# A change to a kernel

A Trainium2 kernel in raw Bass. Each change is traced through the code before it is run; then its result is given, and at the end why.

## The inputs

From the reference program:

~~~python
kernel_name = 'mk_macaron_d2_jaxref_r4_c1d1af'
~~~

The reference program's inputs, by name, type and shape:

~~~text
L0_attn_x: float32 [8, 1024, 256]
L0_attn_Wqkv_w: float32 [768, 256]
L0_attn_Wqkv_b: float32 [768]
L0_attn_out_w: float32 [256, 256]
L0_attn_out_b: float32 [256]
L0_attn_gamma_raw: float32 [16]
L0_ffn_w_gate: float32 [704, 256]
L0_ffn_w_up: float32 [704, 256]
L0_ffn_w_down: float32 [256, 704]
L1_attn_w_q: float32 [256, 256]
L1_attn_w_k: float32 [256, 256]
L1_attn_w_v: float32 [256, 256]
L1_attn_w_o: float32 [256, 256]
L1_attn_gate: float32 [16]
L1_attn_memories: float32 [4, 16, 16, 16]
L1_attn_memory_norms: float32 [4, 16, 16]
L1_ffn_W1: float32 [1024, 256]
L1_ffn_b1: float32 [1024]
L1_ffn_W2: float32 [256, 1024]
L1_ffn_b2: float32 [256]
~~~

## The kernel

This version passes the check below. Parts that the changes do not touch are left out, as marked.

~~~python
from contextlib import ExitStack
import concourse.bass as bass
from concourse import mybir
P = 128
D = 256
NT = 64
NS = 16
NF = 704
NG = 2 * NF
FF = 1024
EPS_LN = 1e-5
EPS_A = 1e-6
# ... lines 13 to 16 left out
R32 = mybir.dt.float32r
ALU = mybir.AluOpType
ACT = mybir.ActivationFunctionType
AX = mybir.AxisListType.X
def macaron(nc, x, wgu, wd, wqkv, bqkv, bv, wo0, bo0, gam, w1, b1, w2, b2, aw, awo, gate, mem, mnorm, cst, out):
    pwd = nc.dram_tensor("pw_scratch", [16, 256], F32, kind="Internal").ap()
    top = ExitStack()
    with top:
        def sb(stack, name, shape, dt=F32):
            return stack.enter_context(nc.sbuf_tensor(name, shape, dt))
        def sem(name):
            return top.enter_context(nc.semaphore("s_" + name))
        PSA = top.enter_context(nc.psum_tensor("ps", [P, 4096], F32))
        PS = [PSA[:, 512 * i:512 * i + 512] for i in range(8)]
# ... lines 31 to 39 left out
        X = sb(top, "X", [P, NT, D])
        ident = sb(top, "ident", [P, P])
        tri = sb(top, "tri", [P, P])
        par = sb(top, "par", [P, 2])
        ones = sb(top, "ones", [P, P])
# ... lines 45 to 49 left out
        rs = [sb(top, f"rs{i}", [P, 4]) for i in range(2)]
        nb = [sb(top, f"nb{i}", [P, 4]) for i in range(2)]
        XN = sb(top, "XN", [P, 4, D])
        XTH = [sb(top, f"XTH{i}", [P, 2, 512], R32) for i in range(2)]
        XTL = [sb(top, f"XTL{i}", [P, 2, 512], R32) for i in range(2)]
        xf = XN[:, :, :].rearrange("p j d -> p (j d)")
        lay0 = ExitStack()
# ... lines 57 to 67 stand in the diff
        HX = [sb(f0, f"fHX{i}", [P, NF]) for i in range(2)]
        sc = [sb(f0, f"fsc{i}", [P, 44]) for i in range(3)]
        sn = sb(f0, "fsn", [P, 44])
        rc = [sb(f0, f"frc{i}", [P, 44]) for i in range(2)]
        HT = [sb(f0, f"fHT{i}", [P, 6, P]) for i in range(2)]
        WN = sb(f0, "WN", [P, 11, D])
# ... lines 74 to 79 stand in the diff
        bq = sb(a0, "a0bq", [P, 4])
        bm = sb(a0, "a0bm", [P, 4])
        bvt = sb(a0, "a0bv", [P, D])
        bot = sb(a0, "a0bo", [P, D])
        pw = sb(a0, "a0pw", [16, 256])
        rev = sb(a0, "a0rev", [P, P])
        g1 = sb(a0, "a0g1", [16, 4])
        DT = sb(a0, "a0DT", [P, 2, 4, 64])
        KD = sb(a0, "a0KD", [P, 16])
# ... lines 89 to 100 stand in the diff
        a0tmp = [sb(a0, f"a0tmp{i}", [P, 2, 32]) for i in range(2)]
        a0S = [sb(a0, f"a0S{i}", [P, 2, 32]) for i in range(4)]
# ... lines 103 to 149 stand in the diff
        d_x = [sem(f"d_x{i}") for i in range(NS)]
        s_set = sem("set")
        s_bn, s_ag, s_ve, s_rs, s_nb = sem("bn"), sem("ag"), sem("ve"), sem("rs"), sem("nb")
        s_xn, s_xb, s_xt, s_xh, s_xl = sem("xn"), sem("xb"), sem("xt"), sem("xh"), sem("xl")
        s_xd = sem("xd")
        chunk = lambda F: (F // 16, F % 16)
        def stats(dve, S, i, k):
            F = 16 * S + i
            b = F % 2
            if k < 4:
                if S == 0 and k == 0:
                    dve.wait_ge(d_x[i], 16)
                elif k == 0:
                    dve.wait_ge(s_xd, 64 * (S - 1) + 4 * i + 4)
                t = dve.bn_stats(st[b][:, k, :], X[:, 4 * i + k, :])
                if k == 3:
                    t.then_inc(s_bn, 1)
            else:
                if k == 4:
                    dve.wait_ge(s_bn, F + 1)
                t = dve.bn_aggr(mv[b][:, k - 4, :], st[b][:, k - 4, :])
                if k == 7:
                    t.then_inc(s_ag, 1)
        def spread(pool, S, i):
            F = 16 * S + i
            b = F % 2
            pool.wait_ge(s_ag, F + 1)
            pool.tensor_scalar(ve[b][:, :], mv[b][:, :, 1], EPS_LN, None, ALU.add).then_inc(s_ve, 1)
            pool.wait_ge(s_ve, F + 1)
            pool.tensor_tensor(rs[b][:, :], ve[b][:, :], nhalf[:, :], ALU.pow).then_inc(s_rs, 1)
            pool.wait_ge(s_rs, F + 1)
            pool.tensor_tensor(nb[b][:, :], mv[b][:, :, 0], rs[b][:, :], ALU.mult).then_inc(s_nb, 1)
            pool.wait_ge(s_nb, 2 * F + 1)
            pool.tensor_scalar(nb[b][:, :], nb[b][:, :], -1.0, None, ALU.mult).then_inc(s_nb, 1)
        def norm(act, S, i):
            F = 16 * S + i
            b = F % 2
            act.wait_ge(s_nb, 2 * F + 2)
            if S in (0, 2) and i:
                act.wait_ge(s_qxv, 8 * S + i)
            elif F:
                act.wait_ge(s_xt, 2 * F)
            for j in range(4):
                t = act.activation(XN[:, j, :], X[:, 4 * i + j, :], ACT.Identity,
                                   scale=rs[b][:, j:j + 1], bias=nb[b][:, j:j + 1])
            t.then_inc(s_xn, 1)
# ... lines 196 to 200 left out
        def turn_pe(pe, F, k, bank, src):
            for j in range(4):
                t = pe.transpose(bank[:, 128 * j:128 * j + 128], src[:, D * j + 128 * k:D * j + 128 * k + 128],
                                 ident[:, :])
            t.then_inc(s_xt, 1)
# ... lines 206 to 238 left out
        s_qxam, s_qxsn, s_qxrc, s_qxv = sem("qxam"), sem("qxsn"), sem("qxrc"), sem("qxv")
        s_qxa, s_qxt, s_qxq, s_qxx = sem("qxa"), sem("qxt"), sem("qxq"), sem("qxx")
        s_gu = sem("gu")
        def x_scale(dve, S, i):
            b, g = i % 2, 8 * S + i
            dve.wait_ge(s_xn, 16 * S + i + 1)
            if i:
                dve.wait_ge(s_xl, 2 * (16 * S + i))
            dve.tensor_reduce(xam, s3(xf), AX, ALU.max, apply_absolute_value=True).then_inc(s_qxam, 1)
            dve.wait_ge(s_qxam, g + 1)
            dve.tensor_scalar(xsn[:, :], xam, 1.0 / 6.0 / NUDGE, 1e-12 / NUDGE, ALU.mult, ALU.max).then_inc(s_qxsn, 1)
            dve.tensor_scalar(xsc[b][:, :], xam, 1.0 / 6.0, 1e-12, ALU.mult, ALU.max)
            dve.wait_ge(s_qxsn, g + 1)
            dve.reciprocal(xrc[:, :], xsn[:, :]).then_inc(s_qxrc, 1)
        def x_value(pool, S, i):
            g = 8 * S + i
            pool.wait_ge(s_qxrc, g + 1)
            if i:
                pool.wait_ge(s_xt, 2 * (16 * S + i))
            pool.tensor_tensor(s3(XV[:, :]), s3(xf), cast16(xrc[:, :], 64), ALU.mult).then_inc(s_qxv, 1)
# ... lines 259 to 264 left out
        def x_grid(dve, S, i, h):
            g = 8 * S + i
            v = XV[:, 512 * h:512 * h + 512]
            dve.wait_ge(s_qxa, 2 * g + h + 1)
            step_up(dve, v, xmag).then_inc(s_qxt, 1)
            dve.wait_ge(s_qxt, 2 * g + h + 1)
            step_down(dve, v, xmag).then_inc(s_qxq, 1)
        def x_scaled(pool, S, i):
            g = 8 * S + i
            pool.wait_ge(s_qxq, 2 * g + 2)
# ... lines 275 to 284 stand in the diff
            turn_act(act, 16 * S + i, k, PS[3])
        def x_low(dve, S, i, k):
            low_dve(dve, 16 * S + i, k, PS[3])
# ... lines 288 to 318 left out
        s_wt, s_wh, s_wl, s_wdt = sem("wt"), sem("wh"), sem("wl"), sem("wdt")
# ... lines 320 to 347 left out
            def low(m):
                k, c0, n = wcol[m]
                sl = slice(128 * c0, 128 * (c0 + n))
                dve.wait_ge(s_wh, m + 1)
                dve.tensor_tensor(WGL[:, k, sl], wbank[m][:, 0:128 * n], WGH[:, k, sl].bitcast(F32),
                                  ALU.subtract).then_inc(s_wl, 1)
# ... lines 354 to 472 left out
        s_sg, s_hm, s_ham, s_hsn, s_hrc = sem("sg"), sem("hm"), sem("ham"), sem("hsn"), sem("hrc")
        s_hv, s_ha, s_hq1, s_hq2, s_hx = sem("hv"), sem("ha"), sem("hq1"), sem("hq2"), sem("hx")
        s_ht, s_he, s_dn = sem("ht"), sem("he"), sem("dn")
# ... lines 476 to 478 left out
        def ffn0_pe(pe, S):
# ... lines 480 to 492 left out
            for n in range(NT + 4):
                t = tb + n
                i, j = n // 4, n % 4
                if 4 <= n < NT + 4:
                    q = t - 4
                    pe.wait_ge(s_he, q + 1)
                    for c in range(6):
# ... lines 500 to 506 stand in the diff
                        pe.wait_ge(s_xl, 2 * (16 * S + i) + 2)
                    up(n, 0)
                if 3 <= n < NT + 3:
                    q = t - 3
                    pe.wait_ge(s_hx, q + 1)
                    if n > 3:
                        pe.wait_ge(s_xd, 64 * S + n - 3)
# ... lines 514 to 521 left out
        def ffn0_act(act, S):
            tb = 32 * S
# ... lines 524 to 530 stand in the diff
                    act.wait_ge(s_hv, q + 1)
                    if n > 1:
                        act.wait_ge(s_hq2, q)
                    act.activation(mag.bitcast(R32), V[(n - 1) % 2][:, :], ACT.Abs, scale=MAGIC).then_inc(s_ha, 1)
# ... lines 535 to 541 left out
                if n < NT:
                    act.wait_ge(s_gu, 3 * t + 2)
                    if n > 1:
                        act.wait_ge(s_hm, t - 1)
# ... lines 546 to 548 left out
                if n < NT and i + 2 < NS:
                    if j == 2:
# ... lines 551 to 556 stand in the diff
                t = tb + n
                u = n % 2
# ... lines 559 to 564 left out
                if 4 <= n < NT + 4:
                    dve.wait_ge(s_dn, t - 3)
                    dve.scalar_tensor_tensor(out=X[:, n - 4, :], in0=down, scalar=0.5,
                                             in1=X[:, n - 4, :], op0=ALU.mult, op1=ALU.add).then_inc(s_xd, 1)
# ... lines 569 to 585 stand in the diff
                    if n > 1:
                        dve.wait_ge(s_hv, t - 1)
                    dve.tensor_tensor(H[u][:, :], PSA[:, NF:NG], SG[u][:, :], ALU.mult).then_inc(s_hm, 1)
                    dve.wait_ge(s_hm, t + 1)
                    if n:
                        dve.wait_ge(s_ha, t)
                    dve.tensor_reduce(am, s3(H[u][:, :]), AX, ALU.max, apply_absolute_value=True).then_inc(s_ham, 1)
# ... lines 593 to 600 left out
        def ffn0_pool(pool, S):
            tb = 32 * S
            for n in range(NT + 2):
# ... lines 604 to 611 left out
                if 2 <= n < NT + 2:
                    q = t - 2
                    pool.wait_ge(s_hq2, q + 1)
                    if n > 3:
                        pool.wait_ge(s_ht, q - 1)
                    pool.tensor_tensor(s3(HX[n % 2][:, :]), s3(V[n % 2][:, :]), cast16(sc[(n - 2) % 3][:, :], 44),
# ... lines 618 to 634 stand in the diff
        s_pj, s_pa, s_qp, s_vp, s_vr, s_vt = sem("pj"), sem("pa"), sem("qp"), sem("vp"), sem("vr"), sem("vt")
        s_kx, s_kp, s_sc, s_am, s_it = sem("kx"), sem("kp"), sem("sc"), sem("am"), sem("it")
        s_av, s_up, s_ss, s_ye, s_op = sem("av"), sem("up"), sem("ss"), sem("ye"), sem("op")
# ... lines 638 to 640 left out
        stated = lambda j: 29 * (j // 16) + min(2 * (j % 16) + 1, 29)
# ... lines 642 to 648 stand in the diff
                    if n % 8 < 7:
                        yield ("u", n)
                if n >= 2:
                    yield ("o", n - 2)
# ... lines 653 to 659 left out
        def emptied0(kind, n, q=0):
# ... lines 661 to 664 left out
            return {"v": (s_vr, n + 1), "s": (s_am, 4 * n + q + 1),
# ... lines 666 to 681 stand in the diff
            for m in range(2):
                rows = slice(64 * m, 64 * m + 64)
                hank = bass.AP(tensor=pwd.tensor, offset=256 * m + 64, ap=[[1, 64], [512, 8], [1, 64]])
                sp.dma_start(hankel[rows, 0:512].rearrange("p (a t) -> p a t", a=8), hank).then_inc(d_hank, 16)
                last = bass.AP(tensor=pwd.tensor, offset=127, ap=[[1, 64], [256, 16], [1, 4]])
                sp.dma_start(hankel[rows, 512:576].rearrange("p (a t) -> p a t", a=16), last).then_inc(d_hank, 16)
# ... lines 688 to 751 stand in the diff
            for n in range(NT):
# ... lines 753 to 759 left out
        def attn0_pe(pe):
# ... lines 761 to 765 left out
            def turn_x(i):
                for k in range(2):
                    bank = take("t", i, k)
                    if k == 0:
                        pe.wait_ge(s_xn, 16 + i + 1)
                    turn_pe(pe, 16 + i, k, bank, xf)
            def proj(i, os):
                F = 16 + i
# ... lines 774 to 824 left out
            def grow(n):
# ... lines 826 to 830 left out
                for k in range(2):
                    for q in range(4):
                        for h in range(2 if n % 8 < 7 else 1):
                            rows, gs = slice(64 * h, 64 * h + 64), slice(32 * q, 32 * q + 32)
                            c = 128 * k + 32 * q
                            t = pe.matmul(banks[h][gs, 32 * k:32 * k + 32], a0KP[n % 2][rows, c:c + 32],
                                          Vt[n % 3][rows, 4 * k + q:256:8], start=True, stop=True,
# ... lines 838 to 844 stand in the diff
                m = n - 1
                i, j = n // 4, n % 4
                if n < NT:
                    F = 16 + i
                    ts = slice(128 * j, 128 * j + 128)
# ... lines 850 to 857 left out
                    for k in range(2):
                        t = pe.transpose(bank[:, 256 + 128 * k:384 + 128 * k], KT[i % 2][:, k, ts], ident[:, :])
# ... lines 860 to 865 stand in the diff
                if n < NT:
# ... lines 867 to 881 left out
        def attn0_act(act):
            def turn_x(i):
                if i > 1:
                    act.wait_ge(s_vp, 4 * (i - 2) + 4)
                for k in range(2):
                    turn_act(act, 16 + i, k, bank0("t", i, k))
            def proj(i, os):
# ... lines 889 to 892 left out
                for o in os:
                    bank = bank0("p", i, o)
                    act.wait_ge(s_pj, 4 * i + o + 1)
                    if o < 2:
                        act.activation(QT[w][:, o, :], bank[:, :], ACT.Identity,
                                       bias=bq[:, o:o + 1]).then_inc(s_pa, 1)
                    else:
                        act.activation(KT[w][:, o - 2, :], bank[:, :], ACT.Identity, scale=0.25, bias=bq[:, o:o + 1])
                        for m in range(2):
                            t = act.activation(KM[w][:, o - 2, :].rearrange("p (b m t) -> p b m t", b=8, m=2)[:, :, m, :],
# ... lines 903 to 913 stand in the diff
                if n < NT:
# ... lines 915 to 917 left out
                    act.activation(VK[n % 2][:, :], bank0("v", n)[:, :], ACT.Copy).then_inc(s_vr, 1)
# ... lines 919 to 932 left out
        def attn0_dve(dve):
            def low(i):
                for k in range(2):
                    low_dve(dve, 16 + i, k, bank0("t", i, k))
# ... lines 937 to 957 left out
            def state(j):
# ... lines 959 to 967 left out
                if j % 16:
                    dve.wait_ge(s_ss, masked(j))
                    for k in range(2):
                        t = dve.scalar_tensor_tensor(
                            out=a0S[u][:, k, :], in0=a0S[(j - 1) % 4][:, k, :], scalar=GQ[:, k, 63:64],
# ... lines 973 to 983 stand in the diff
                    decay(n)
# ... lines 985 to 987 left out
                if n >= 2:
# ... lines 989 to 992 left out
                    dve.tensor_tensor(X[:, p, :], bank0("o", p)[:, 0:256], X[:, p, :], ALU.add).then_inc(s_xd, 1)
                if n < NT and j == 2 and i + 2 < NS:
                    for k in range(8):
                        stats(dve, 1, i + 2, k)
                if n < NT and i + 1 < NS:
                    if j == 0:
                        low(i + 1)
                    if j == 1:
# ... lines 1001 to 1007 stand in the diff
            for n in range(NT):
# ... lines 1009 to 1013 left out
                pool.tensor_tensor(Vt[n % 3][:, :], VK[n % 2][:, 0:256], bvt[:, :], ALU.add).then_inc(s_vt, 1)
# ... lines 1015 to 1024 left out
        def attn0_end(e):
            e.wait_ge(s_op, NT)
            e.wait_ge(s_ye, NT)
            e.wait_ge(s_xd, 64 + NT)
            e.wait_ge(s_xb, NS)
        d_aw, d_a1 = sem("d_aw"), sem("d_a1")
        s_a1v, s_a1h, s_a1l, s_mb, s_g1 = sem("a1v"), sem("a1h"), sem("a1l"), sem("mb"), sem("g1")
        s_v1z, s_on = sem("v1z"), sem("on")
        d_b1, d_w = sem("d_b1"), [sem("d_w1"), sem("d_w2")]
        s_tern, s_ternp = sem("tern"), sem("ternp")
        s_u1, s_ge, s_hh, s_hl, s_d1 = sem("u1"), sem("ge"), sem("hh"), sem("hl"), sem("d1")
# ... lines 1036 to 1078 stand in the diff
        off = gt[:, 3, :].rearrange("p (a b) -> p b a", b=2)
        off = bass.AP(tensor=off.tensor, offset=off.offset, ap=[list(off.ap[0]), [1, 2], [0, 16], [2, 8]])
# ... lines 1081 to 1086 stand in the diff
            sp.dma_start(a1WO[:, :, :], awo.rearrange("(k p) n -> p k n", p=P)).then_inc(d_aw, 16)
        def attn1_set_act(act, n):
            k, cs = part1(n)
# ... lines 1090 to 1093 left out
            act.activation(a1WH[:, k, cs], a1WS[:, k, cs], ACT.Copy).then_inc(s_a1h, 1)
        def attn1_set_dve(dve, n):
# ... lines 1096 to 1127 left out
            if n > 3:
                k, cs = part1(n - 4)
                dve.wait_ge(s_a1h, n - 3)
                dve.tensor_tensor(a1WL[:, k, cs], a1WS[:, k, cs], a1WH[:, k, cs].bitcast(F32),
# ... lines 1132 to 1137 stand in the diff
            pool.memset(ON[:, :, :], 0.0).then_inc(s_v1z, 1)
            pool.wait_ge(s_v1z, 1)
            for k in range(2):
                for b in range(2):
                    rows = slice(64 * b, 64 * b + 64)
# ... lines 1143 to 1148 left out
        def ffn1_pe(pe, S):
            tb = 64 * (S - 3)
            def turn_x(i):
                F = 16 * S + i
                pe.wait_ge(s_xn, F + 1)
                for k in range(2):
                    if i:
# ... lines 1156 to 1164 stand in the diff
                if S == 5 and m == 4:
                    pe.wait_ge(n_yte, NT)
                    pe.wait_ge(s_xd, 64 * 5)
                if m < 8 * NS:
                    F = 16 * S + i
# ... lines 1170 to 1196 left out
        def ffn1_act(act, S):
            tb = 64 * (S - 3)
            def turn_x(i):
                if i > 1:
                    act.wait_ge(s_u1, tb + 8 * (i - 2) + 8)
# ... lines 1202 to 1209 stand in the diff
                i, f = m // 8, m % 8
                u, w = m % 4, m % 8
# ... lines 1212 to 1214 left out
                act.activation(Hf[u][:, :], PS[m % 2][:, :], ACT.Gelu, bias=B1[:, f:f + 1]).then_inc(s_ge, 1)
# ... lines 1216 to 1225 left out
        def ffn1_dve(dve, S):
            tb = 64 * (S - 3)
            def low(i):
                if i > 1:
# ... lines 1230 to 1239 stand in the diff
                    dve.wait_ge(s_hh, tb + m + 1)
                    dve.tensor_tensor(Hl[m % 8][:, :], Hf[m % 4][:, :], Hh[m % 8][:, :].bitcast(F32),
                                      ALU.subtract).then_inc(s_hl, 1)
                    if f == 0 and (i + 1 < NS or S == 3):
                        for k in range(8):
                            stats(dve, *chunk(16 * S + i + 1), k)
# ... lines 1246 to 1253 left out
                if q >= 0 and q % 8 == 7:
# ... lines 1255 to 1258 left out
                    for j in range(4):
                        o = PS[4 + 2 * v + j // 2][:, 256 * (j % 2):256 * (j % 2) + 256]
                        n = 4 * i + j
                        dve.scalar_tensor_tensor(out=X[:, n, :], in0=o, scalar=0.5, in1=X[:, n, :], op0=ALU.mult,
# ... lines 1263 to 1269 stand in the diff
                spread(pool, 4, 0)
                spread(pool, 4, 1)
        def store_sp(sp):
            for i in range(NS):
                sp.wait_ge(s_xd, 64 * 5 + 4 * i + 4)
# ... lines 1275 to 1325 left out
        def attn1_pe(pe):
# ... lines 1327 to 1332 left out
            def turn_x(i):
                bank = take("t", i)
                pe.wait_ge(s_xn, 64 + i + 1)
                for k in range(2):
                    turn_pe(pe, 64 + i, k, bank[:, 512 * k:512 * k + 512], xf)
            def proj(i, g):
                F = 64 + i
# ... lines 1340 to 1348 left out
            def values_keys(n):
                i, j = n // 4, n % 4
                F = 64 + i
# ... lines 1352 to 1498 left out
            def turn_x(i):
                if i > 1:
                    act.wait_ge(n_vk, 4 * (i - 2) + 4)
                for k in range(2):
                    turn_act(act, 64 + i, k, half1(k, "t", i))
# ... lines 1504 to 1573 left out
            def low(i):
                for k in range(2):
                    low_dve(dve, 64 + i, k, half1(k, "t", i))
# ... lines 1577 to 1714 left out
            attn1_sp(sp)
            store_sp(sp)
# ... lines 1717 to 1730 stand in the diff
            attn1_act(act)
            ffn1_act(act, 5)
        @block.gpsimd
# ... lines 1734 to 1741 stand in the diff
            ffn0_pool(pool, 2)
# ... lines 1743 to 1746 left out
        @block.vector
# ... lines 1748 to 1760 stand in the diff
            attn1_dve(dve)
            ffn1_dve(dve, 5)
        @block.tensor
# ... lines 1764 to 1776 stand in the diff
            attn1_pe(pe)
            ffn1_pe(pe, 5)
def kernel(L0_attn_x, L0_attn_Wqkv_w, L0_attn_Wqkv_b, L0_attn_out_w, L0_attn_out_b, L0_attn_gamma_raw,
# ... lines 1780 to 1790 left out
    wqkv = a(L0_attn_Wqkv_w).T
    wqkv = np.concatenate([wqkv[:, 0:512], wqkv[:, 512:768][:, eo]], axis=1)
# ... lines 1793 to 1826 left out
~~~

## The check

Each version is built for the chip and then run in the instruction-level simulator with its race detector on. The run must end, and the outputs must be finite and agree with the reference within bounds. A version can fail by a data race, a semaphore race, a deadlock, NaN or inf, wrong values, a read of memory that it has not written, or a refusal by the build. The simulator fills memory that was never written with NaN and refuses most reads of bytes that still belong to an earlier tile.

## Change 1, to the kernel above

~~~diff
--- before.py
+++ after.py
@@ -57,11 +57,11 @@
         WGH = sb(lay0, "WGH", [P, 2, NG], R32)
         WGL = sb(lay0, "WGL", [P, 2, NG], R32)
         WDT = sb(lay0, "WDT", [P, 6, D])
+        XV = sb(lay0, "fXV", [P, 4 * D])
+        xsc = [sb(lay0, f"fxsc{i}", [P, 64]) for i in range(2)]
+        xsn = sb(lay0, "fxsn", [P, 64])
+        xrc = sb(lay0, "fxrc", [P, 64])
         f0 = ExitStack()
-        XV = sb(f0, "fXV", [P, 4 * D])
-        xsc = [sb(f0, f"fxsc{i}", [P, 64]) for i in range(2)]
-        xsn = sb(f0, "fxsn", [P, 64])
-        xrc = sb(f0, "fxrc", [P, 64])
         SG = [sb(f0, f"fSG{i}", [P, NF]) for i in range(2)]
         H = [sb(f0, f"fH{i}", [P, NF]) for i in range(2)]
         V = [sb(f0, f"fV{i}", [P, NF]) for i in range(2)]
@@ -74,6 +74,16 @@
         WDN = sb(f0, "WDN", [P, 2, NF])
         f0.close()
         a0 = ExitStack()
+        QTb = sb(a0, "a0qt1", [P, 2, 512])
+        KMb = sb(a0, "a0km1", [P, 2, 1024])
+        KTb = sb(a0, "a0kt1", [P, 2, 512])
+        QPb = sb(a0, "a0qp1", [P, 2, 512])
+        a0A = [sb(a0, f"a0A{i}", [P, 1024]) for i in range(2)]
+        VK = [sb(a0, f"a0vk{i}", [P, 512]) for i in range(2)]
+        QT = [sb(a0, "a0qt0", [P, 2, 512]), QTb]
+        KM = [sb(a0, "a0km0", [P, 2, 1024]), KMb]
+        KT = [sb(a0, "a0kt0", [P, 2, 512]), KTb]
+        QP = [sb(a0, "a0qp0", [P, 2, 512]), QPb]
         a0WH = sb(a0, "a0wh", [P, 2, 768], R32)
         a0WL = sb(a0, "a0wl", [P, 2, 768], R32)
         a0WO = sb(a0, "a0wo", [P, 2, D])
@@ -89,12 +99,6 @@
         GQ = sb(a0, "a0GQ", [P, 2, 64])
         bdp = sb(a0, "a0bdp", [P, 32])
         par25 = sb(a0, "a0par", [P, 2])
-        QT = [sb(a0, f"a0qt{i}", [P, 2, 512]) for i in range(2)]
-        KM = [sb(a0, f"a0km{i}", [P, 2, 1024]) for i in range(2)]
-        KT = [sb(a0, f"a0kt{i}", [P, 2, 512]) for i in range(2)]
-        QP = [sb(a0, f"a0qp{i}", [P, 2, 512]) for i in range(2)]
-        a0A = [sb(a0, f"a0A{i}", [P, 1024]) for i in range(2)]
-        VK = [sb(a0, f"a0vk{i}", [P, 512]) for i in range(2)]
         Vt = [sb(a0, f"a0vt{i}", [P, D]) for i in range(3)]
         VP = [sb(a0, f"a0vp{i}", [P, 2, D]) for i in range(2)]
         a0KP = [sb(a0, f"a0kp{i}", [P, D]) for i in range(2)]
@@ -103,47 +107,53 @@
         a0YT = [sb(a0, f"a0YT{i}", [P, D]) for i in range(2)]
         a0.close()
         lay0.close()
-        lay1 = top.enter_context(ExitStack())
-        W1T = sb(lay1, "W1T", [P, 2, FF], R32)
-        W2T = sb(lay1, "W2T", [P, 8, D], R32)
-        B1 = sb(lay1, "B1", [P, 8])
-        B2 = sb(lay1, "B2", [P, D])
         f1 = ExitStack()
-        tws = [sb(f1, f"tws{i}", [P, 2048]) for i in range(2)]
-        tam = [sb(f1, f"tam{i}", [P, 64]) for i in range(2)]
-        ta1 = [sb(f1, f"ta1{i}", [P, 4]) for i in range(2)]
-        ta = [sb(f1, f"ta{i}", [P, 2048]) for i in range(2)]
         Hh = [sb(f1, f"gHh{i}", [P, 512], R32) for i in range(8)]
         Hl = [sb(f1, f"gHl{i}", [P, 512], R32) for i in range(8)]
         Hf = [sb(f1, f"gHf{i}", [P, 512]) for i in range(4)]
         f1.close()
         a1 = ExitStack()
-        a1WH = sb(a1, "a1wh", [P, 2, 768], R32)
-        a1WL = sb(a1, "a1wl", [P, 2, 768], R32)
-        a1WO = sb(a1, "a1wo", [P, 2, D])
-        MBC = sb(a1, "a1mb", [P, 2, 128])
-        TR = sb(a1, "a1tr", [P, 64])
-        ON = sb(a1, "a1on", [P, 2, 32])
-        S0 = sb(a1, "a1s0", [P, 2, 64])
-        a1S = [sb(a1, f"a1S{i}", [P, 2, 64]) for i in range(4)]
-        VP1 = [sb(a1, f"a1vp{i}", [P, 2, 288]) for i in range(2)]
-        PRY = sb(a1, "a1pry", [P, 1536])
-        RC = sb(a1, "a1rc", [P, 10, 80])
-        CF = [sb(a1, f"a1cf{i}", [P, 64]) for i in range(2)]
-        RM = [sb(a1, f"a1rm{i}", [P, 64]) for i in range(2)]
         SQ = [sb(a1, f"a1sq{i}", [P, 2, 512]) for i in range(4)]
         SK = sb(a1, "a1sk", [P, 2, 512])
         KM1 = [sb(a1, f"a1km{i}", [P, 2, 1024]) for i in range(2)]
         a1A = sb(a1, "a1A", [P, 1024])
         VK1 = [sb(a1, f"a1vk{i}", [P, 768]) for i in range(2)]
         NU = [sb(a1, f"a1nu{i}", [P, 384]) for i in range(2)]
-        L = sb(a1, "a1l", [P, 10, 384])
-        sx = [sb(a1, f"a1sx{i}", [P, 16]) for i in range(3)]
         PR2 = sb(a1, "a1P2", [P, 1024])
         a1YT = [sb(a1, f"a1YT{i}", [P, D]) for i in range(2)]
+        VP1 = [sb(a1, f"a1vp{i}", [P, 2, 288]) for i in range(2)]
+        CF = [sb(a1, f"a1cf{i}", [P, 64]) for i in range(2)]
+        RM = [sb(a1, f"a1rm{i}", [P, 64]) for i in range(2)]
+        sx = [sb(a1, f"a1sx{i}", [P, 16]) for i in range(3)]
+        a1.close()
+        lay1 = top.enter_context(ExitStack())
+        sb(lay1, "over", [P, 15920])
+        W1T = sb(lay1, "W1T", [P, 2, FF], R32)
+        W2T = sb(lay1, "W2T", [P, 8, D], R32)
+        B1 = sb(lay1, "B1", [P, 8])
+        B2 = sb(lay1, "B2", [P, D])
+        t1 = ExitStack()
+        tws = [sb(t1, f"tws{i}", [P, 2048]) for i in range(2)]
+        tam = [sb(t1, f"tam{i}", [P, 64]) for i in range(2)]
+        tsum = sb(t1, "tsum", [P, 2])
+        ta1 = [sb(t1, f"ta1{i}", [P, 4]) for i in range(2)]
+        ta = [sb(t1, f"ta{i}", [P, 512]) for i in range(2)]
+        t1.close()
+        a1w = ExitStack()
+        a1WH = sb(a1w, "a1wh", [P, 2, 768], R32)
+        a1WL = sb(a1w, "a1wl", [P, 2, 768], R32)
+        a1WO = sb(a1w, "a1wo", [P, 2, D])
+        MBC = sb(a1w, "a1mb", [P, 2, 128])
+        TR = sb(a1w, "a1tr", [P, 64])
+        ON = sb(a1w, "a1on", [P, 2, 32])
+        S0 = sb(a1w, "a1s0", [P, 2, 64])
+        a1S = [sb(a1w, f"a1S{i}", [P, 2, 64]) for i in range(4)]
+        PRY = sb(a1w, "a1pry", [P, 1536])
+        RC = sb(a1w, "a1rc", [P, 10, 80])
+        L = sb(a1w, "a1l", [P, 10, 384])
         PR = [PRY[:, 0:1024], PR2[:, :]]
         Y = [PRY[:, 1024:1280], PRY[:, 1280:1536]]
-        a1.close()
+        a1w.close()
         d_id, d_tri, d_par, d_g = sem("d_id"), sem("d_tri"), sem("d_par"), sem("d_g")
         s_g1a = sem("g1a")
         d_wgu, d_wd = [sem(f"d_wgu{i}") for i in range(4)], sem("d_wd")
@@ -275,10 +285,13 @@
             pool.tensor_tensor(s3(XV[:, :]), s3(XV[:, :]), cast16(xsc[i % 2][:, :], 64), ALU.mult).then_inc(s_qxx, 1)
         def x_turn_pe(pe, S, i, k):
             F = 16 * S + i
-            pe.wait_ge(s_qxx, 8 * S + i + 1)
+            if i < NS:
+                pe.wait_ge(s_qxx, 8 * S + i + 1)
+            else:
+                pe.wait_ge(s_xn, F + 1)
             if F or k:
                 pe.wait_ge(s_xl, 2 * F + k)
-            turn_pe(pe, F, k, PS[3], XV)
+            turn_pe(pe, F, k, PS[3], XV if i < NS else xf)
         def x_turn_act(act, S, i, k):
             if i > 1:
                 act.wait_ge(s_gu, 3 * (32 * S + 4 * (i - 2) + 3) + 3)
@@ -500,7 +513,16 @@
                         m = 128 if c < 5 else 64
                         h = pe.matmul(down, HT[n % 2][0:m, c, :], WDT[0:m, c, :], start=(c == 0), stop=(c == 5))
                     h.then_inc(s_dn, 1)
-                if n < NT and j in (2, 3) and i + 1 < NS:
+                if n == 34 and S == 0:
+                    pe.wait_ge(s_qxx, i + 2)
+                    attn0_set_pe(pe, 0)
+                if n == 38 and S == 0:
+                    pe.wait_ge(s_qxx, i + 2)
+                    attn0_set_pe(pe, 1)
+                if n == 22 and S == 2:
+                    pe.wait_ge(s_qxx, 16 + i + 2)
+                    ffn1_set_pe(pe)
+                if n < NT and j in (2, 3):
                     x_turn_pe(pe, S, i + 1, j - 2)
                 if n < NT:
                     if j == 0:
@@ -524,7 +546,9 @@
             for n in range(NT + 3):
                 t = tb + n
                 i, j = n // 4, n % 4
-                if n < NT and j in (2, 3) and i + 1 < NS:
+                if n in (34, 38) and S == 0:
+                    attn0_set_act(act, 2 + (n - 34) // 4)
+                if n < NT and j in (2, 3):
                     x_turn_act(act, S, i + 1, j - 2)
                 if 1 <= n < NT + 1:
                     q = t - 1
@@ -551,6 +575,10 @@
                         norm(act, S, i + 2)
                     if j == 3:
                         x_mag(act, S, i + 2, 0)
+                if n == NT - 4:
+                    norm(act, S + 1, 0)
+                if n in (8, 9) and S == 0:
+                    attn0_set_act(act, n - 8)
         def ffn0_dve(dve, S):
             tb = 32 * S
             for n in range(NT + 5):
@@ -569,17 +597,19 @@
                 if 2 <= n < NT + 2:
                     dve.wait_ge(s_hq1, q + 1)
                     step_down(dve, v, mag).then_inc(s_hq2, 1)
-                if n < NT and i + 1 < NS:
-                    if j < 2:
-                        x_grid(dve, S, i + 1, j)
-                    else:
-                        x_low(dve, S, i + 1, j - 2)
-                if n < NT and i + 2 < NS:
-                    if j < 3:
-                        for k in ((0, 1), (2, 3), (4, 5, 6, 7))[j]:
-                            stats(dve, S, i + 2, k)
-                    else:
-                        x_scale(dve, S, i + 2)
+                if n in when0 and S == 0:
+                    attn0_set_dve(dve, when0.index(n))
+                if n in when1 and S == 2:
+                    ffn1_set_dve(dve, when1.index(n))
+                if n < NT and j < 2 and i + 1 < NS:
+                    x_grid(dve, S, i + 1, j)
+                if n < NT and j > 1:
+                    x_low(dve, S, i + 1, j - 2)
+                if n < NT and j < 3 and i + 2 <= NS:
+                    for k in ((0, 1), (2, 3), (4, 5, 6, 7))[j]:
+                        stats(dve, *chunk(16 * S + i + 2), k)
+                if n < NT and j == 3 and i + 2 < NS:
+                    x_scale(dve, S, i + 2)
                 if n < NT:
                     dve.wait_ge(s_sg, t + 1)
                     dve.wait_ge(s_gu, 3 * t + 3)
@@ -618,17 +648,14 @@
                                        ALU.mult).then_inc(s_hx, 1)
                 if n < NT and j == 1 and i + 1 < NS:
                     x_scaled(pool, S, i + 1)
-                if n < NT and i + 2 < NS:
-                    if j == 2:
-                        spread(pool, S, i + 2)
-                    if j == 3:
-                        x_value(pool, S, i + 2)
-        def ffn0_end(e, S):
-            e.wait_ge(s_dn, 32 * S + NT)
-            e.wait_ge(s_he, 32 * S + NT)
-            e.wait_ge(s_hx, 32 * S + NT)
-            e.wait_ge(s_xd, 64 * S + NT)
-        d_wqkv, d_a0, d_pw, d_hank = sem("d_wqkv"), sem("d_a0"), sem("d_pw"), sem("d_hank")
+                if n < NT and j == 2 and i + 2 <= NS:
+                    spread(pool, *chunk(16 * S + i + 2))
+                if n < NT and j == 3 and i + 2 < NS:
+                    x_value(pool, S, i + 2)
+        def ffn0_banks(pe, S):
+            pe.wait_ge(s_hm, 32 * S + NT)
+            pe.wait_ge(s_hq2, 32 * S + NT)
+        d_wqkv, d_a0, d_pw, d_hank, d_gam = sem("d_wqkv"), sem("d_a0"), sem("d_pw"), sem("d_hank"), sem("d_gam")
         s_a0h, s_a0l, s_bm, s_ga, s_gb, s_dt, s_dte = (sem("a0h"), sem("a0l"), sem("bm"), sem("ga"), sem("gb"),
                                                       sem("dt"), sem("dte"))
         s_pz, d_vp = sem("pz"), [sem("d_vp0"), sem("d_vp1")]
@@ -642,7 +669,7 @@
         def numbered(names):
             return {name: i for i, name in enumerate(names)}
         def slots0():
-            yield from [("t", 0, 0), ("t", 0, 1), *[("p", 0, o) for o in range(4)]]
+            yield from [("p", 0, o) for o in range(4)]
             for n in range(NT + 2):
                 if n < NT:
                     yield from [("v", n), *[("s", n, q) for q in range(4)]]
@@ -666,16 +693,15 @@
                     "u": (s_ss, masked(2 * n + 1)), "o": (s_xd, 64 + n + 1)}[kind]
         hankel = QP[0][:, :, :].rearrange("p k t -> p (k t)")
         def attn0_set_sp(sp):
-            ffn0_end(sp, 0)
-            for k in range(2):
-                sp.dma_start(KM[k][:, :, :].rearrange("p k t -> p (k t)")[:, 0:768],
-                             wqkv[128 * k:128 * k + 128, :]).then_inc(d_wqkv, 16)
+            sp.dma_start(g1[:, 0:1], gam).then_inc(d_gam, 16)
             sp.dma_start(rev[:, :], cst[1]).then_inc(d_a0, 16)
             sp.dma_start(a0WO[:, :, :], wo0.rearrange("(k p) n -> p k n", p=P)).then_inc(d_a0, 16)
             sp.dma_start(bq[:, :], bqkv).then_inc(d_a0, 16)
             sp.dma_start(bvt[:, :], bv.broadcast_to([P, D])).then_inc(d_a0, 16)
             sp.dma_start(bot[:, :], bo0.broadcast_to([P, D])).then_inc(d_a0, 16)
-            sp.dma_start(g1[:, 0:1], gam).then_inc(d_a0, 16)
+            sp.wait_ge(s_wt, 12)
+            for k in range(2):
+                sp.dma_start(KM[0][:, k, 0:768], wqkv[128 * k:128 * k + 128, :]).then_inc(d_wqkv, 16)
             sp.wait_ge(s_gb, 12)
             sp.dma_start(pwd[:, :], pw[:, :]).then_inc(d_pw, 16)
             sp.wait_ge(d_pw, 16)
@@ -688,64 +714,73 @@
             for k in range(2):
                 rep = bass.AP(tensor=pwd.tensor, offset=8 * k * 256 + 128, ap=[[256, 8], [0, 16], [1, 64]])
                 sp.dma_start(GQ[:, k, :], rep).then_inc(d_hank, 16)
-        def attn0_set_act(act):
-            ffn0_end(act, 0)
-            act.wait_ge(d_wqkv, 32)
-            for k in range(2):
-                act.activation(a0WH[:, k, :], KM[k][:, :, :].rearrange("p k t -> p (k t)")[:, 0:768],
-                               ACT.Copy).then_inc(s_a0h, 1)
-            act.wait_ge(d_a0, 96)
+        def attn0_set_exp(act):
+            act.wait_ge(d_gam, 16)
             act.activation(g1[:, 1:2], g1[:, 0:1], ACT.Exp, scale=-1.0).then_inc(s_ga, 1)
             act.wait_ge(d_g, 16)
             act.activation(gt[:, 1, :], gt[:, 0, :], ACT.Exp, scale=-1.0).then_inc(s_g1a, 1)
-            act.wait_ge(s_dt, 2)
-            act.activation(DT[:, :, :, :].rearrange("p k q t -> p (k q t)"), PS[0][:, :], ACT.Copy)
-            act.activation(KD[:, :], PS[1][:, 0:64].rearrange("p (h t) -> p h t", h=16)[:, :, 0], ACT.Copy).then_inc(s_dte, 1)
-        def attn0_set_dve(dve):
-            ffn0_end(dve, 0)
-            for k in range(2):
-                dve.wait_ge(s_a0h, k + 1)
-                dve.tensor_tensor(a0WL[:, k, :], KM[k][:, :, :].rearrange("p k t -> p (k t)")[:, 0:768],
-                                  a0WH[:, k, :].bitcast(F32), ALU.subtract).then_inc(s_a0l, 1)
-            dve.wait_ge(d_a0, 96)
-            dve.wait_ge(d_par, 16)
-            dve.tensor_scalar(bq[:, 2:4], bq[:, 2:4], 0.25, None, ALU.mult).then_inc(s_bm, 1)
-            dve.wait_ge(s_bm, 1)
-            dve.tensor_tensor(bm[:, 0:2], bq[:, 2:4], par[:, 0:1].broadcast_to([P, 2]), ALU.mult)
-            dve.tensor_tensor(bm[:, 2:4], bq[:, 2:4], par[:, 1:2].broadcast_to([P, 2]), ALU.mult)
-            dve.tensor_scalar(par25[:, :], par[:, :], 0.25, None, ALU.mult).then_inc(s_bm, 1)
-            dve.tensor_copy(bdp[:, 0:16], par[:, 0:1].broadcast_to([P, 16]))
-            dve.tensor_copy(bdp[:, 16:32], par[:, 1:2].broadcast_to([P, 16])).then_inc(s_bm, 1)
-            dve.wait_ge(s_ga, 1)
-            dve.tensor_scalar(g1[:, 2:3], g1[:, 1:2], 1.0, None, ALU.add).then_inc(s_gb, 1)
-            dve.wait_ge(s_gb, 1)
-            dve.reciprocal(g1[:, 3:4], g1[:, 2:3]).then_inc(s_gb, 1)
-            dve.wait_ge(s_gb, 2)
-            dve.memset(pw[:, 0:127], 0.0).then_inc(s_gb, 1)
-            dve.memset(pw[:, 127:128], 1.0).then_inc(s_gb, 1)
-            dve.tensor_copy(pw[:, 128:129], g1[:, 3:4]).then_inc(s_gb, 1)
-            for j in range(7):
-                n = 2 ** j
-                dve.wait_ge(s_gb, 5 + j)
-                dve.tensor_scalar(pw[:, 128 + n:128 + 2 * n], pw[:, 128:128 + n], pw[:, 127 + n:128 + n], None,
-                                  ALU.mult).then_inc(s_gb, 1)
-        def attn0_set_pe(pe):
-            ffn0_end(pe, 0)
+        def attn0_set_act(act, n):
+            if n < 2:
+                act.wait_ge(d_wqkv, 32)
+                act.activation(a0WH[:, n, :], KM[0][:, n, 0:768], ACT.Copy).then_inc(s_a0h, 1)
+            if n == 2:
+                act.wait_ge(s_dt, 1)
+                act.activation(DT[:, :, :, :].rearrange("p k q t -> p (k q t)"), PS[3][:, :], ACT.Copy).then_inc(s_dte, 1)
+            if n == 3:
+                act.wait_ge(s_dt, 2)
+                act.activation(KD[:, :], PS[3][:, 0:64].rearrange("p (h t) -> p h t", h=16)[:, :, 0],
+                               ACT.Copy).then_inc(s_dte, 1)
+        when0 = (10, 11, 12, 13, 14, 15, 16, 17)
+        def attn0_set_dve(dve, n):
+            if n < 2:
+                dve.wait_ge(s_a0h, n + 1)
+                dve.tensor_tensor(a0WL[:, n, :], KM[0][:, n, 0:768], a0WH[:, n, :].bitcast(F32),
+                                  ALU.subtract).then_inc(s_a0l, 1)
+            if n == 2:
+                dve.wait_ge(d_a0, 80)
+                dve.wait_ge(d_par, 16)
+                dve.tensor_scalar(bq[:, 2:4], bq[:, 2:4], 0.25, None, ALU.mult).then_inc(s_bm, 1)
+                dve.wait_ge(s_bm, 1)
+                dve.tensor_tensor(bm[:, 0:2], bq[:, 2:4], par[:, 0:1].broadcast_to([P, 2]), ALU.mult)
+                dve.tensor_tensor(bm[:, 2:4], bq[:, 2:4], par[:, 1:2].broadcast_to([P, 2]), ALU.mult).then_inc(s_bm, 1)
+            if n == 3:
+                dve.tensor_scalar(par25[:, :], par[:, :], 0.25, None, ALU.mult)
+                dve.tensor_copy(bdp[:, 0:16], par[:, 0:1].broadcast_to([P, 16]))
+                dve.tensor_copy(bdp[:, 16:32], par[:, 1:2].broadcast_to([P, 16])).then_inc(s_bm, 1)
+            if n == 4:
+                dve.wait_ge(s_ga, 1)
+                dve.tensor_scalar(g1[:, 2:3], g1[:, 1:2], 1.0, None, ALU.add).then_inc(s_gb, 1)
+                dve.wait_ge(s_gb, 1)
+                dve.reciprocal(g1[:, 3:4], g1[:, 2:3]).then_inc(s_gb, 1)
+            if n == 5:
+                dve.wait_ge(s_gb, 2)
+                dve.memset(pw[:, 0:127], 0.0).then_inc(s_gb, 1)
+                dve.memset(pw[:, 127:128], 1.0).then_inc(s_gb, 1)
+                dve.tensor_copy(pw[:, 128:129], g1[:, 3:4]).then_inc(s_gb, 1)
+            if n > 5:
+                for j in range(0, 4) if n == 6 else range(4, 7):
+                    a = 2 ** j
+                    dve.wait_ge(s_gb, 5 + j)
+                    dve.tensor_scalar(pw[:, 128 + a:128 + 2 * a], pw[:, 128:128 + a], pw[:, 127 + a:128 + a], None,
+                                      ALU.mult).then_inc(s_gb, 1)
+        def attn0_set_pe(pe, n):
             pe.wait_ge(d_hank, 96)
-            pe.wait_ge(d_a0, 96)
-            pe.matmul(PS[0][:, :], rev[:, :], hankel[:, 0:512], start=True, stop=True).then_inc(s_dt, 1)
-            pe.matmul(PS[1][:, 0:64], rev[:, :], hankel[:, 512:576], start=True, stop=True).then_inc(s_dt, 1)
+            pe.wait_ge(d_a0, 80)
+            src = hankel[:, 0:512] if n == 0 else hankel[:, 512:576]
+            pe.matmul(PS[3][:, 0:512 if n == 0 else 64], rev[:, :], src, start=True, stop=True).then_inc(s_dt, 1)
+            pe.wait_ge(s_dte, n + 1)
         def attn0_set_pool(pool):
-            ffn0_end(pool, 0)
+            pool.wait_ge(s_qxv, 2)
             for v in VP:
                 pool.memset(v[64:128, :, 0:128], 0.0)
                 t = pool.memset(v[0:64, :, 128:256], 0.0)
             t.then_inc(s_pz, 1)
+            pool.wait_ge(s_pz, 1)
         def attn0_ready(e):
             e.wait_ge(s_a0l, 2)
             e.wait_ge(s_bm, 3)
             e.wait_ge(d_hank, 96)
-            e.wait_ge(s_dte, 1)
+            e.wait_ge(s_dte, 2)
             e.wait_ge(s_pz, 1)
         def attn0_sp(sp):
             attn0_ready(sp)
@@ -838,7 +873,7 @@
                                           skip_group_check=True)
                             if k == 1 and q == 3:
                                 t.then_inc(s_up, 1)
-            turn_x(0)
+            ffn0_banks(pe, 0)
             proj(0, (0, 1))
             proj(0, (2, 3))
             for n in range(NT + 2):
@@ -860,6 +895,8 @@
                     t.then_inc(s_kx, 1)
                 if n < NT:
                     scores(n)
+                if n == 0:
+                    pe.wait_ge(s_xd, NT)
                 if 0 <= m < NT:
                     enter(m)
                     values(m)
@@ -903,11 +940,10 @@
                                                bank[:, :].rearrange("p (b t) -> p b t", b=8), ACT.Identity,
                                                scale=par25[:, m:m + 1], bias=bm[:, 2 * m + o - 2:2 * m + o - 1])
                         t.then_inc(s_pa, 1)
-            norm(act, 1, 0)
-            turn_x(0)
             proj(0, (0, 1))
             proj(0, (2, 3))
             norm(act, 1, 1)
+            act.wait_ge(s_dn, NT)
             for n in range(NT + 1):
                 m = n - 1
                 i, j = n // 4, n % 4
@@ -973,11 +1009,8 @@
                             in1=a0tmp[j % 2][:, k, :], op0=ALU.mult, op1=ALU.add)
                     t.then_inc(s_ss, 1)
             for k in range(8):
-                stats(dve, 1, 0, k)
-            low(0)
+                stats(dve, 1, 1, k)
             late(0)
-            for k in range(8):
-                stats(dve, 1, 1, k)
             for n in range(NT + 2):
                 i, j = n // 4, n % 4
                 if n < NT:
@@ -1001,7 +1034,6 @@
                         late(i + 1)
         def attn0_pool(pool):
             attn0_ready(pool)
-            spread(pool, 1, 0)
             add_bias(pool, 1, 0, bot[:, :], 0)
             spread(pool, 1, 1)
             add_bias(pool, 1, 1, bot[:, :], 0)
@@ -1036,43 +1068,57 @@
         d_out = sem("d_out")
         LAG = 5
         def ffn1_set_sp(sp):
-            ffn0_end(sp, 2)
+            attn0_end(sp)
             sp.dma_start(B1[:, :], b1).then_inc(d_b1, 16)
             sp.dma_start(B2[:, :], b2.broadcast_to([P, D])).then_inc(d_b1, 16)
             for n, src in enumerate((w1, w2)):
                 k = 2 if n == 0 else 8
                 sp.dma_start(tws[n][:, :].rearrange("p (k n) -> p k n", k=k),
                              src.rearrange("(k p) n -> p k n", p=P)).then_inc(d_w[n], 16)
-        def ffn1_set_dve(dve):
-            ffn0_end(dve, 2)
-            for n, dst in enumerate((W1T, W2T)):
-                ws, a1_, a = tws[n], ta1[n], ta[n]
-                dve.wait_ge(d_w[n], 16)
-                dve.tensor_reduce(tam[n][:, :], ws[:, :].rearrange("p (a b) -> p a b", b=32), AX, ALU.add,
-                                  apply_absolute_value=True).then_inc(s_tern, 1)
-                dve.wait_ge(s_tern, 6 * n + 1)
-                dve.tensor_reduce(a1_[:, 0:1], tam[n][:, :], AX, ALU.add).then_inc(s_tern, 1)
-                dve.wait_ge(s_ternp, n + 1)
-                dve.tensor_scalar(a1_[:, 1:2], PS[n][:, 0:1], 1.0 / (FF * D), 1e-8, ALU.mult,
-                                  ALU.max).then_inc(s_tern, 1)
-                dve.wait_ge(s_tern, 6 * n + 3)
-                dve.tensor_scalar(a1_[:, 2:3], a1_[:, 1:2], 0.5, None, ALU.mult)
-                dve.tensor_scalar(a1_[:, 3:4], a1_[:, 1:2], -0.5, None, ALU.mult).then_inc(s_tern, 1)
-                dve.wait_ge(s_tern, 6 * n + 4)
-                dve.tensor_scalar(a[:, :], ws[:, :], a1_[:, 3:4], None, ALU.is_lt).then_inc(s_tern, 1)
-                dve.wait_ge(s_tern, 6 * n + 5)
-                dve.scalar_tensor_tensor(out=dst[:, :, :].rearrange("p k n -> p (k n)"), in0=ws[:, :],
-                                         scalar=a1_[:, 2:3], in1=a[:, :], op0=ALU.is_gt,
+        when1 = (*range(8, 16), 17, 22, *range(24, 32), 33)
+        def ffn1_set_dve(dve, step):
+            if step < 8:
+                n, c = divmod(step, 4)
+                if c == 0:
+                    dve.wait_ge(d_w[n], 16)
+                t = dve.tensor_reduce(tam[n][:, 16 * c:16 * c + 16],
+                                      tws[n][:, 512 * c:512 * c + 512].rearrange("p (a b) -> p a b", b=32), AX, ALU.add,
+                                      apply_absolute_value=True)
+                if c == 3:
+                    t.then_inc(s_tern, 1)
+            if step == 8:
+                dve.wait_ge(s_tern, 2)
+                dve.tensor_reduce(tsum[:, 0:1], tam[0][:, :], AX, ALU.add)
+                dve.tensor_reduce(tsum[:, 1:2], tam[1][:, :], AX, ALU.add).then_inc(s_tern, 1)
+            if step == 9:
+                dve.wait_ge(s_ternp, 1)
+                for n in range(2):
+                    t = dve.tensor_scalar(ta1[n][:, 1:2], PS[3][:, n:n + 1], 1.0 / (FF * D), 1e-8, ALU.mult, ALU.max)
+                t.then_inc(s_tern, 1)
+                dve.wait_ge(s_tern, 4)
+                for n in range(2):
+                    dve.tensor_scalar(ta1[n][:, 2:3], ta1[n][:, 1:2], 0.5, None, ALU.mult)
+                    t = dve.tensor_scalar(ta1[n][:, 3:4], ta1[n][:, 1:2], -0.5, None, ALU.mult)
+                t.then_inc(s_tern, 1)
+            if 10 <= step < 18:
+                n, c = divmod(step - 10, 4)
+                cs = slice(512 * c, 512 * c + 512)
+                v, a = tws[n][:, cs], ta[c % 2]
+                dst = (W1T, W2T)[n][:, :, :].rearrange("p k n -> p (k n)")[:, cs]
+                dve.wait_ge(s_tern, 5 + 2 * (step - 10))
+                dve.tensor_scalar(a[:, :], v, ta1[n][:, 3:4], None, ALU.is_lt).then_inc(s_tern, 1)
+                dve.wait_ge(s_tern, 6 + 2 * (step - 10))
+                dve.scalar_tensor_tensor(out=dst, in0=v, scalar=ta1[n][:, 2:3], in1=a[:, :], op0=ALU.is_gt,
                                          op1=ALU.subtract).then_inc(s_tern, 1)
-            dve.wait_ge(d_b1, 32)
-            dve.tensor_scalar(B2[:, :], B2[:, :], 0.5, None, ALU.mult).then_inc(s_tern, 1)
+            if step == 18:
+                dve.wait_ge(d_b1, 32)
+                dve.tensor_scalar(B2[:, :], B2[:, :], 0.5, None, ALU.mult).then_inc(s_tern, 1)
         def ffn1_set_pe(pe):
-            ffn0_end(pe, 2)
-            for n in range(2):
-                pe.wait_ge(s_tern, 6 * n + 2)
-                pe.matmul(PS[n][:, 0:1], ones[:, :], ta1[n][:, 0:1], start=True, stop=True).then_inc(s_ternp, 1)
+            pe.wait_ge(s_tern, 3)
+            pe.matmul(PS[3][:, 0:2], ones[:, :], tsum[:, :], start=True, stop=True).then_inc(s_ternp, 1)
+            pe.wait_ge(s_tern, 4)
         def ffn1_ready(e):
-            e.wait_ge(s_tern, 13)
+            e.wait_ge(s_tern, 22)
         a1WS = PRY[:, :].rearrange("p (k n) -> p k n", k=2)
         MM = VK1[0][:, 0:128].rearrange("p (a e) -> p a e", e=16)
         MN = VK1[0][:, 128:136].rearrange("p (k m) -> p k m", k=2)
@@ -1081,6 +1127,7 @@
         part1 = lambda n: (n % 2, slice(0, 512) if n < 2 else slice(512, 768))
         def attn1_set_sp(sp):
             ffn1_ready(sp)
+            sp.wait_ge(s_xd, 64 * 2 + NT)
             sp.dma_start(VK1[0][:, 0:128], mem.rearrange("p k m e -> p (k m e)")).then_inc(d_a1, 16)
             sp.dma_start(MN, mnorm).then_inc(d_a1, 16)
             sp.dma_start(a1WS, aw.rearrange("(k p) n -> p k n", p=P)).then_inc(d_aw, 16)
@@ -1132,6 +1179,7 @@
                                   ALU.subtract).then_inc(s_a1l, 1)
         def attn1_set_pool(pool):
             ffn1_ready(pool)
+            pool.wait_ge(s_xd, 64 * 2 + NT)
             pool.memset(S0[:, :, :], 0.0).then_inc(s_on, 1)
             for v in VP1:
                 pool.memset(v[:, :, :], 0.0)
@@ -1156,9 +1204,11 @@
                         pe.wait_ge(s_xl, 2 * F - 1 + k)
                     turn_pe(pe, F, k, PS[2 + k], xf)
             if S == 3:
-                turn_x(0)
+                ffn0_banks(pe, 2)
             for m in range(8 * NS + LAG):
                 i, f = m // 8, m % 8
+                if S == 3 and m == LAG:
+                    pe.wait_ge(s_xd, 64 * 2 + NT)
                 if S == 5 and m == 0:
                     for s, v in emptied1(*order1[(len(order1) - 1) // 3 * 3]):
                         pe.wait_ge(s, v)
@@ -1202,8 +1252,7 @@
                 for k in range(2):
                     turn_act(act, 16 * S + i, k, PS[2 + k])
             if S == 3:
-                norm(act, 3, 0)
-                turn_x(0)
+                act.wait_ge(s_dn, 64 + NT)
             else:
                 act.wait_ge(n_mo, NT)
             for m in range(8 * NS):
@@ -1230,10 +1279,6 @@
                     dve.wait_ge(s_u1, tb + 8 * (i - 2) + 8)
                 for k in range(2):
                     low_dve(dve, 16 * S + i, k, PS[2 + k])
-            if S == 3:
-                for k in range(8):
-                    stats(dve, 3, 0, k)
-                low(0)
             for m in range(8 * NS + LAG):
                 i, f = m // 8, m % 8
                 if m < 8 * NS:
@@ -1263,7 +1308,7 @@
                                                  op1=ALU.add).then_inc(s_xd, 1)
         def ffn1_pool(pool, S):
             for i in range(NS):
-                if S == 3 or i:
+                if i:
                     spread(pool, S, i)
                 add_bias(pool, S, i, B2[:, :], 0)
             if S == 3:
@@ -1717,14 +1762,13 @@
         @block.scalar
         def _(act):
             start_act(act)
+            attn0_set_exp(act)
             ffn0_act(act, 0)
-            attn0_set_act(act)
             attn0_ready(act)
             attn0_act(act)
             attn0_end(act)
             before_act(act, 2)
             ffn0_act(act, 2)
-            ffn0_end(act, 2)
             ffn1_ready(act)
             ffn1_act(act, 3)
             attn1_ready(act)
@@ -1734,8 +1778,8 @@
         def _(pool):
             set_pool(pool)
             start_pool(pool)
+            attn0_set_pool(pool)
             ffn0_pool(pool, 0)
-            attn0_set_pool(pool)
             attn0_pool(pool)
             attn0_end(pool)
             before_pool(pool, 2)
@@ -1748,13 +1792,11 @@
         def _(dve):
             start_dve(dve)
             ffn0_dve(dve, 0)
-            attn0_set_dve(dve)
             attn0_ready(dve)
             attn0_dve(dve)
             attn0_end(dve)
             before_dve(dve, 2)
             ffn0_dve(dve, 2)
-            ffn1_set_dve(dve)
             ffn1_ready(dve)
             ffn1_dve(dve, 3)
             attn1_ready(dve)
@@ -1764,13 +1806,11 @@
         def _(pe):
             start_pe(pe)
             ffn0_pe(pe, 0)
-            attn0_set_pe(pe)
             attn0_ready(pe)
             attn0_pe(pe)
             attn0_end(pe)
             before_pe(pe, 2)
             ffn0_pe(pe, 2)
-            ffn1_set_pe(pe)
             ffn1_ready(pe)
             ffn1_pe(pe, 3)
             attn1_ready(pe)
~~~

### Trace

1. The diff in order.
- XV, xsc, xsn and xrc move from f0 to lay0. Six a0 names move to the front of a0.
- f1 and a1 now start at the lay0 base. lay1 gets the 15920-word filler "over", then W1T, W2T, B1, B2, t1 and a1w.
- x_turn_pe takes i == NS with source xf.
- ffn0_pe, act, dve and pool carry chunk 16S+16, and the first three the set-up steps: PS[3], s_dt, s_dte, s_tern, s_ternp.
- ffn0_end goes and ffn0_banks comes. d_gam splits from d_a0.
- attn0 and ffn1 lose their first stats, norm, turn and low. attn1_set waits s_xd 192.

2. f0 in words, with the small paddings: SG, H, V and HX take 5632; sc, sn and rc bring 5920; HT ends at 7456; WN ends at 10272; WDN ends at 11680. The a0 front is QTb, KMb, KTb, QPb (5120), a0A (7168), VK (8192), then QT0 to 9216, KM0 to 11264, KT0 to 12288, QP0 to 13312, and a0WH after it. Can an early write hit a live f0 buffer? The early targets are KM0, QP0, a0WH and everything above. Only KM0 meets f0, over WN and WDN, and its DMA follows `sp.wait_ge(s_wt, 12)`. The weight turns are left out. Six wcol groups plus six WDT chunks match 12, and the visible FFN code has no other use of WN.

3. Low a0 buffers at the end of ffn0: proj(0) writes index 0 only, which lies above HT. ACT then does `act.wait_ge(s_dn, NT)` before VK[0], at 7168 over HT, and before QT[1]. TensorE finishes matmuls in order, so s_dn 64 covers every HT read. a0A follows scores, which follow the down matmuls on PE. This holds.

4. lay1: lay0 holds 2816+2816+1536+1280 = 8448, so HT ends at 15904, under the filler's 15920. a1 sums to 15536, also under it. W1T and the tws (20280 to 24376) sit over old a0 bytes; `attn0_end(sp)` precedes their loads, and DVE has passed attn0_end. B1 and B2 touch the old WDN place. Only attn0_set_sp uses s_wt as a load gate here, and WGH stays in lay0 through attn0, so no second weight load shows.

5. Do ffn1 and attn1_set overlap? f1 ends at 10240. VK1[0] begins at 4096+1024+4096+1024 = 10240, and VP1 is at 14080. They are disjoint from f1. Against f0's H and HT, the new `s_xd, 64 * 2 + NT` waits order them. Hf at 8192 covers xsc and SG; ACT waits s_dn 128 first.

6. Space is tight. Top: X 16384, ident, tri and ones 384, par 2, five short lines near 140 (bn tiles 48+16, ve 8, nhalf 4, gt 64), rs and nb 16, XN, XTH and XTL 5120. That gives 22046. lay1 reaches 20280+10784 = 31064 (a1w: 3072+512+256+64+64+128+512+1536+800+3840). The sum is 53110 words, or 212440 bytes. The limit, about 208 KiB, is about 212,800, leaving about 400 bytes. Five lines are unseen, and small paddings would take perhaps 136. a0 peaks lower, at 30142. It fits, narrowly.

7. Attn0 set-up counts. d_a0 has rev, a0WO, bq, bvt and bot, which is 80. d_hank has 4+2 DMAs, which is 96. s_gb: 2 + 3 + 7 = 12. s_bm: 3. when0 has eight entries for steps 0 to 7, and step 6 waits 5..8, step 7 9..11. The SP wait for 12 is met at DVE n=17; PE needs it at n=34.

8. PS[3] at S=0, n=34: i=8, and s_qxx 10 means chunk 9 is scaled. The up at n=32 waited for s_xl of chunk 8, so earlier readers are done. ACT runs the DT copy before its x_turn_act, and PE waits s_dte 1. n=38 gives step 3, s_qxx 11 and s_dte 2. No cycle.

9. s_tern: steps 3 and 7 make 2, step 8 makes 3, step 9 makes 4 and 5. Steps 10 to 17 wait 5+2(s-10) and end at 21; step 18 makes 22. when1 has 8+1+1+8+1 = 19 entries. At n=22 PE waits s_qxx 16+7 = 23, which is chunk 6, then s_tern 3 from n=17, then 4 from DVE at n=22. Could DVE be stuck first? Its s_dn t-3 comes from PE's down at n=22, ahead of the set-up. Its step_up needs s_ha from ACT n=21. ACT's x_turn_act at n=22 waits for PE, but DVE step 9 needs nothing from ACT n=22. It closes.

10. Chunk 16 in S=0: stats at n=56..58 wait s_xd 4; spread is at n=58. Norm at n=60 waits s_xt 32, the turns of chunk 15 at n=58 and 59. PE at n=62 waits s_xn 17 and s_xl 32+k, and XTH[0] is freed by `s_gu` 3·59+3. All are reached. In S=2 F=48 and stats wait s_xd 132. XN has no other reader by then, since x_value of chunk 15 preceded its turn. rs[0] and mv[0] are free because x_scale of chunk 14 waited s_xn.

11. PSUM handover: ffn0_banks waits s_hm and s_hq2, covering gate/up and mag. Proj waits for the new chunk's halves. Could scores(0) enter the bank of down before s_xd 64? The bank map is left out. The visible late(0) stands after all X updates on DVE, a strict FIFO, and appears to come before scores. In ffn1, m < LAG uses PS[0..1] and the turns PS[2..3], with the s_xd wait at m == LAG before PS[4..].

12. Removed blocks: spread(1,0) and spread(3,0) have their replacement at n=58, so `if i:` is right. The dropped "t" slots match the dropped turn_x(0). attn0_set_pool waits s_qxv 2 and fills VP, above every f0 byte. d_gam 16 precedes the Exp.

13. No fault found. The riskiest access is KM0's load over WN and WDN, closed by s_wt 12. Behind it are the narrow margin in space and the first attention bank slots. The forecast is a pass.

Verdict before the run: it passes the check (chance of passing: 75 in 100).

### Result

The version passed the check.

## Why change 1 passed

A near version failed with a data race:

~~~text
RaceCondition: Serialization hazard (Pool instruction with Q7 core 4 writing SBUF partitions 64-79 then Pool instruction with Q7 core 0 writing SBUF partitions 64-79): the earlier instruction is Pool instruction #30 and engine Pool is only synchronized with Pool instructions through #27 when the current instruction issues; two Q7 cores both reading, or both writing, the same 16 SBUF partitions at the same time can corrupt data and hang the Pool engine (seen on trn2 hardware). Make the Pool engine wait for the earlier instruction's completion before it issues the current one.
Earlier instruction:
[cut]
~~~

From that version to this one:

~~~diff
--- before.py
+++ after.py
@@ -128,5 +128,5 @@
         a1.close()
         lay1 = top.enter_context(ExitStack())
-        sb(lay1, "over", [P, 15880])
+        sb(lay1, "over", [P, 15920])
         W1T = sb(lay1, "W1T", [P, 2, FF], R32)
         W2T = sb(lay1, "W2T", [P, 8, D], R32)
@@ -771,4 +771,5 @@
             pe.wait_ge(s_dte, n + 1)
         def attn0_set_pool(pool):
+            pool.wait_ge(s_qxv, 2)
             for v in VP:
                 pool.memset(v[64:128, :, 0:128], 0.0)
~~~

The fragile place is the first memset of `attn0_set_pool`, which now stands right after `start_pool(pool)`. `x_value` writes XV from partition 0, so core 4 writes partitions 64-79. `pool.memset(v[64:128, :, 0:128], 0.0)` starts at 64, so there core 0 writes 64-79.

The rule comes from the message: two Q7 cores must not write the same 16 partitions at once, even at different bytes. The GPSIMD page states that consecutive Pool instructions are no barrier between cores.

The near version lacks `pool.wait_ge(s_qxv, 2)`. Its message has Pool synchronized only through #27 when core 0 follows #30, where core 4 wrote. The pair is likely the second `x_value` product and this memset, since `start_pool` is left out and `ffn0_pool` begins with chunk i + 2. The second product raises s_qxv to 2, so the added wait holds the memset until that product has finished.

Before the change, `ffn0_end(pool, 0)` waited for s_hx at 64, the completion of Pool's own last products. On the way out, `pool.wait_ge(s_pz, 1)` keeps the next full-height instruction behind the last memset. Among the memsets, overlapping partitions always have the same core.

On a chip. No chip run of this version is shown, and a pass in the simulator leaves that open.

The trace in hindsight. The forecast was right. Only step 12 touched the decisive place: it noted "attn0_set_pool waits s_qxv 2 and fills VP, above every f0 byte", but judged it by addresses and never asked which Q7 core writes partitions 64-79. The closing wait was therefore seen without its purpose, and step 13 ranked KM0's load as the riskiest access instead. Step 2's twelve s_wt increments, step 6's short top-level tiles and step 11's bank slots rested on left-out lines. The pass settles the fit in space, and in the simulator the PSUM handover and the s_wt gate.

To carry over. When Pool work that starts at partition 64 is moved next to Pool work that starts at 0, check for a wait on completion in both directions, even if the buffers are disjoint. The Q7 cores are counted from each operand's start partition.
